# A four-level cascade of attention and feed-forward blocks over eight batches

A Trainium2 kernel in raw Bass, and a series of changes to it. Each change is traced through the code, then its result is given.

The kernel runs eight batches through four attention levels with 16 heads in four groups; levels 1 and 2 are followed by feed-forward blocks. For each group PE forms scores in the two `MX` banks, Vector reduces them to negated row maxima in `nm`, and PE transposes `nm` so that ACT can copy the rows into `nmT`. PE then adds those shifts to the scores in the `SC` banks, ACT takes the exponential into `Pr`, and the `PV` banks collect the weighted values. Pool prepares mask rows, level 0 partial sums and powers, while SP loads and stores. Counting semaphores such as `mx_done`, `nmT_ready`, `p_ready` and `s_msk` order the engines, each with a fixed number of increments per batch.

## The inputs

The reference program's inputs, by name, type and shape:

~~~text
x: float32 [8, 128, 256]
ctx_2048: float32 [8, 128, 256]
mask_BxS2_ik0: int32 [8, 128]
mask_BxS2_bf1: bool [8, 128]
mask_Bx1x2048_bf1: bool [8, 1, 256]
L0_xattn_Wqkv0: float32 [3072, 128]
L0_xattn_Wqkv1: float32 [3072, 128]
L0_xattn_Winj0: float32 [3072, 128]
L0_xattn_Winj1: float32 [3072, 128]
L0_xattn_Wo: float32 [128, 1024]
L0_xattn_bo: float32 [128]
L0_xattn_r_w_bias: float32 [16, 64]
L1_xattn_q_w: float32 [256, 256]
L1_xattn_q_b: float32 [256]
L1_xattn_kv_w: float32 [256, 512]
L1_xattn_kv_b: float32 [512]
L1_xattn_out_w: float32 [256, 256]
L1_xattn_out_b: float32 [256]
L1_xattn_postnorm_w: float32 [256]
L1_xattn_mlp_w1: float32 [256, 1024]
L1_xattn_mlp_b1: float32 [1024]
L1_xattn_mlp_w2: float32 [1024, 256]
L1_xattn_mlp_b2: float32 [256]
L2_xattn_ln1_w: float32 [256]
L2_xattn_ln1_b: float32 [256]
L2_xattn_q_w: float32 [256, 256]
L2_xattn_q_b: float32 [256]
L2_xattn_k_w: float32 [256, 256]
L2_xattn_k_b: float32 [256]
L2_xattn_v_w: float32 [256, 256]
L2_xattn_v_b: float32 [256]
L2_xattn_cproj_w: float32 [256, 256]
L2_xattn_cproj_b: float32 [256]
L2_xattn_ln2_w: float32 [256]
L2_xattn_ln2_b: float32 [256]
L2_xattn_fc_w: float32 [256, 1024]
L2_xattn_fc_b: float32 [1024]
L2_xattn_proj_w: float32 [1024, 256]
L2_xattn_proj_b: float32 [256]
L3_xattn_Wq: float32 [128, 128]
L3_xattn_bq: float32 [128]
L3_xattn_Wk: float32 [128, 128]
L3_xattn_bk: float32 [128]
L3_xattn_Wv: float32 [128, 128]
L3_xattn_bv: float32 [128]
~~~

## The kernel

This version passes the check below. Parts that the changes do not touch are left out, as marked.

~~~python
from contextlib import ExitStack
import concourse.bass as bass
from concourse import mybir
from concourse.alu_op_type import AluOpType as ALU
F32 = mybir.dt.float32
BF16 = mybir.dt.bfloat16
I32 = mybir.dt.int32
U8 = mybir.dt.uint8
ACT = mybir.ActivationFunctionType
AX_X = mybir.AxisListType.X
P = 128
B = 8
D = 256
NH = 16
HG = 4
NG = NH // HG
NQKV = 3 * NH * 64
NEG = -(2.0 ** 100)
GELU_C = 0.7978845608028654
GELU_A = 0.044715
COLS = {}
for _name, _n in (("bo", 1), ("rwb", 8), ("qb1", 2), ("kb1", 2), ("b1", 8), ("qb2", 2), ("kb2", 2),
                  ("fcb", 8), ("bq", 1), ("bk", 1), ("pw", 2), ("ln1w", 2), ("ln1b", 2), ("ln2w", 2), ("ln2b", 2)):
    COLS[_name] = (sum(n for _, n in COLS.values()), _n)
NCOLS = sum(n for _, n in COLS.values())
ROWS = {}
# ... lines 27 to 29 left out
NROWS = sum(n for _, n in ROWS.values())
STEPS = {0: 4, 1: 2, 2: 1, 3: 4}
SC_BASE = {0: 0, 1: 16, 2: 24, 3: 28}
SC_N = 44
PV_BASE = {0: 0, 1: 10, 2: 14, 3: 18}
PV_N = 20
MX_UNITS = [(L, g, u) for L in (0, 1) for g in range(NG) for u in [*range(STEPS[L]), "T"]]
MX_UNITS += [(2, 0, 0), (2, 1, 0), (2, 0, "T"), (2, 2, 0), (2, 3, 0), (2, 2, "T")]
MX_UNITS += [(3, g, u) for g in range(NG) for u in [*range(STEPS[3]), "T"]]
MX_N = len(MX_UNITS)
SHIFTS = [(L, g) for L, g, u in MX_UNITS if u == "T"]
SHIFT_N = len(SHIFTS)
N_MSK = 7
V_STEPS = 8 + 2 + 8 * 2 + 4
P_STEPS = 7
F_STEPS = 7
PROJ = [f"qp{i}" for i in range(4)] + [f"kp{i}" for i in range(4)] + [f"vp{i}" for i in range(4)]
BODY = ["wo", "kp0", "kp1", "kp2", "q1", "k1", "v1", "v1c", "qp0", "o1", "qp1", "oT", "vp0", "m0", "m1", "k2",
        "vp1", "w2", "qp2", "v2", "yT", "vp2", "q2", "kp3", "o2", "k3", "yT2", "v3", "n0", "n1", "vp3", "w4",
        "q3", "qp3"]
LAST = [u for u in BODY if u not in PROJ]
TAKEN = {"wo": ("x0", 1, 1),
# ... lines 52 to 57 left out
def build(nc, z_in, ctxT_in, ctx_in, mask1, mask2, mask3, w0, wo, w1qk, w1v, w1o, w1a, w1b,
          w2qkv, w2o, w2a, w2b, w3, cols_in, rows_in, ident_in, hmask_in, sel_in, out):
    with ExitStack() as stack:
        def sb(name, shape, dt=F32):
            return stack.enter_context(nc.sbuf_tensor(name, shape, dt))
        def ps(name):
            return stack.enter_context(nc.psum_tensor(name, [P, 512], F32))
        def sem(name):
            return stack.enter_context(nc.semaphore(name))
        MX = [ps(f"MX{i}") for i in range(2)]
        SC = [ps(f"SC{i}") for i in range(2)]
        PV = [ps(f"PV{i}") for i in range(2)]
        GP = [ps(f"GP{i}") for i in range(2)]
        W0 = sb("W0", [P, 6, 4, 512])
        WO = sb("WO", [P, 8, P])
# ... lines 73 to 77 left out
        WA = sb("WA", [P, 2, 1024])
        WB = sb("WB", [P, 8, D])
        W3 = sb("W3", [P, 3, P])
        cols = sb("cols", [P, NCOLS])
        rows = sb("rows", [P, NROWS])
        ident = sb("ident", [P, P])
        identb = sb("identb", [P, P], BF16)
        hmask = sb("hmask", [P, 8 + 16])
        sel = sb("sel", [P, 2 * HG, P], BF16)
        ones = sb("ones", [P, 64])
        stat0 = sb("stat0", [P, 20])
        work = sb("work", [P, 3 * HG * D])
        sel32 = work[:, 0:2 * HG * P].rearrange("p (h k) -> p h k", k=P)
        A0 = work[:, 0:8 * D].rearrange("p (c l) -> p c l", l=D)
        Q12 = work[:, 0:NH * P].rearrange("p (h l) -> p h l", l=P)
        Q3 = work[:].rearrange("p (h l) -> p h l", l=D)
        X, T, G = (work[:, 1024 * i:1024 * i + 1024] for i in range(3))
        zP = sb("zP", [P, D])
        uP = sb("uP", [P, D])
# ... lines 97 to 100 left out
        K0 = sb("K0", [P, 8, D])
        K0b = sb("K0b", [P, 2, 2, D], BF16)
        Qb = sb("Qb", [P, 2, HG, D], BF16)
        V0 = sb("V0", [P, 2, 1024])
        Pr = sb("Pr", [P, 4, 512])
        Psum = sb("Psum", [P, 2, 512])
        nm = sb("nm", [P, 2, 2, HG], BF16)
        nmT = sb("nmT", [P, 2, D], BF16)
        U3 = sb("U3", [P, NG, D])
        x0, lat, junk, rec = (U3[:, i, :] for i in range(4))
        K1 = sb("K1", [P, 2, D])
        K1b = sb("K1b", [P, 2, D], BF16)
        V1 = sb("V1", [P, 2, NH, 32])
# ... lines 114 to 147 left out
        scratch = nc.dram_tensor("scratch", [P, NG, D], F32, kind="Internal").ap()
        def col(name, i=0):
            return cols[:, COLS[name][0] + i:COLS[name][0] + i + 1]
        def colrange(name, a, b):
            return cols[:, COLS[name][0] + a:COLS[name][0] + b]
# ... lines 153 to 156 left out
            sem(n) for n in ("ld_proj", "ld_cols", "ld_par", "ld_rows", "ld_wo", "ld_w1", "ld_w2", "ld_w3", "ld_mlp", "ld_ctx",
                             "ld_res", "ld_msk", "ld_c3", "st_u3", "st_out"))
        const_p, const_v = sem("const_p"), sem("const_v")
        mx_full = [sem(f"mx_full{i}") for i in range(2)]
        gp_full = [sem(f"gp_full{i}") for i in range(2)]
        sc_full, pv_done, den_done = sem("sc_full"), sem("pv_done"), sem("den_done")
        mx_done, nmT_ready, p_ready, ps_ready = (
            sem(n) for n in ("mx_done", "nmT_ready", "p_ready", "ps_ready"))
        (s_Q0, s_Qb, s_K0, s_V0, s_A0, s_x0, s_x0T, s_var0, s_pow0, s_latT, s_lat, s_hT, s_Qx, s_K1, s_K1b, s_V1, s_K2,
         s_K2b, s_V2, s_K3, s_K3b, s_v3, s_V3, s_Ax, s_U3) = (sem("s_" + n) for n in (
             "Q0", "Qb", "K0", "V0", "A0", "x0", "x0T", "var0", "pow0", "latT", "lat", "hT", "Qx", "K1", "K1b", "V1", "K2",
             "K2b", "V2", "K3", "K3b", "v3", "V3", "Ax", "U3"))
        (s_res1, s_res2, s_xa, s_ssq, s_var, s_pow, s_xb, s_oT, s_X, s_sq, s_T, s_th, s_G, s_x1, s_x3) = (
            sem("s_" + n) for n in ("res1", "res2", "xa", "ssq", "var", "pow", "xb", "oT", "X", "sq", "T", "th",
# ... lines 171 to 177 left out
        def is_last(b):
            return isinstance(b, int) and b == B - 1
        class Order:
            def __init__(self, names, base, b):
                self.names, self.base, self.b = names, base, b
            def at(self, name):
                n = self.names.index(name)
                return n % 2, self.base + n // 2
# ... lines 186 to 202 left out
        def mx_bank_taken(b, n):
            L, g, u = MX_UNITS[n - 2]
            k = b - 1 if n < 2 else b
            if u == "T":
                return nmT_ready, SHIFT_N * k + SHIFTS.index((L, g)) + 1
            return mx_done, SC_N * k + SC_BASE[L] + g * STEPS[L] + u + 1
        def pv_bank_taken(b, m):
# ... lines 210 to 216 left out
            return s_U3, 2 * k + m - PV_BASE[3] + 1
        def wait(eng, s, value):
            if isinstance(value, int) and value <= 0:
                return
            eng.wait_ge(s, value)
# ... lines 222 to 224 left out
            def begin(self, b):
                self.b, self.n = b, 0
            def wait(self, *waits):
                for s, v in waits:
                    wait(self.eng, s, v)
                wait(self.eng, self.s, self.b * self.per_batch + self.n)
                self.eng.tensor_tensor(self.scratch, half[:], half[:], ALU.add).then_inc(self.s, 1)
                self.n += 1
            def end(self):
                assert self.n == self.per_batch, self.n
# ... lines 235 to 237 left out
            def begin(self, b):
                self.b, self.n = b, 0
# ... lines 240 to 246 left out
            def end(self):
                assert self.n == self.per_batch, self.n
        def shifts(b, L, g):
            return SHIFT_N * b + SHIFTS.index((L, g // 2 * 2 if L == 2 else g)) + 1
# ... lines 251 to 255 left out
        def order_of_maxima(L):
            steps = STEPS[L]
            before = [[] for _ in range(NG * steps + 1)]
            if L == 2:
                before[-1], before[0], before[1] = [(0, 0), (1, 0), (0, "T"), (2, 0)], [(3, 0)], [(2, "T")]
                return before
            for _, g, u in (unit for unit in MX_UNITS if unit[0] == L):
                at = g * steps - 1 if u == "T" else g * steps + u - steps - 1
                before[max(at, -1)].append((g, u))
            return before
        EARLY = {11: 2, 12: 2, 13: 1, 14: 1}
        def early_maxima(n):
            units = order_of_maxima(0)[-1]
            if n is None:
                return units
            at = sum(count for m, count in EARLY.items() if m < n)
            return units[at:at + EARLY.get(n, 0)]
# ... lines 273 to 280 left out
        def _(sp):
# ... lines 282 to 286 left out
            for i in range(6):
# ... lines 288 to 290 left out
                if i == 2:
                    sp.dma_start(ident[:], ident_in).then_inc(ld_par, 16)
                    sp.dma_start(hmask[:], hmask_in).then_inc(ld_par, 16)
                    sp.dma_start(sel32, sel_in).then_inc(ld_par, 16)
            sp.dma_start(WO[:], wo).then_inc(ld_wo, 16)
            sp.dma_start(rows[:], rows_in.to_broadcast([P, NROWS])).then_inc(ld_rows, 16)
            for dst, src in ((W1QK, w1qk), (W1V, w1v), (W1O, w1o)):
                sp.dma_start(dst[:], src).then_inc(ld_w1, 16)
            load_mlp(w1a, w1b)
            for dst, src in ((W2QKV, w2qkv), (W2O, w2o)):
                sp.dma_start(dst[:], src).then_inc(ld_w2, 16)
            sp.dma_start(W3[:], w3).then_inc(ld_w3, 16)
            def store_batch(b):
                sp.wait_ge(s_o3, b + 1)
                sp.dma_start(out[b], C3[:, 3, :]).then_inc(st_out, 16)
            def body(b):
                wait(sp, s_V3, b)
                sp.dma_start(hT[:, :, 0:P], ctxT_in[b]).then_inc(ld_ctx, 16)
                sp.dma_start(uC[:], ctx_in[b]).then_inc(ld_ctx, 16)
                wait(sp, s_x0, b)
                sp.dma_start(zR[:], z_in[b]).then_inc(ld_res, 16)
                wait(sp, s_msk, N_MSK * b)
                sp.dma_start(m1row[0:1, :], mask1[b]).then_inc(ld_msk, 16)
                sp.dma_start(m1col[:], mask1[b].rearrange("o p -> p o")).then_inc(ld_msk, 16)
                sp.dma_start(m2row[0:1, :], mask2[b]).then_inc(ld_msk, 16)
                sp.dma_start(m2col[:], mask2[b].rearrange("o p -> p o")).then_inc(ld_msk, 16)
                sp.dma_start(m3row[:], mask3[b].to_broadcast([P, D])).then_inc(ld_msk, 16)
                for c in range(2):
                    sp.dma_start(m3col[:, c:c + 1], mask3[b][:, c * P:c * P + P].rearrange("o p -> p o"))\
                        .then_inc(ld_msk, 16)
                if not is_last(b):
                    for s in (s_Q0, s_K0, s_V0):
# ... lines 323 to 343 left out
        def _(pe):
            def project(name, o, k):
                bank, n = o.at(name)
                i = int(name[-1])
                if name in ("qp0", "kp0"):
                    pe.wait_ge(ld_proj, 32 * k + 32)
                if n >= 1 if isinstance(n, int) else True:
                    pe.wait_ge(*o.bank_taken(name))
                if name[0] in "qk":
                    for c in range(2):
                        piece, at = divmod((2 * i + c + (8 if name[0] == "k" else 0)) * P, 512)
                        pe.wait_ge(ld_w0[piece], 16)
                        for s in range(2):
                            dst = GP[bank][:, c * D + s * P:c * D + s * P + P]
                            pe.matmul(dst, W0[:, piece, 2 * s, at:at + P], zP[:, s * P:s * P + P],
                                      start=True, stop=False)
                            mm = pe.matmul(dst, W0[:, piece, 2 * s + 1, at:at + P], uP[:, s * P:s * P + P],
                                           start=False, stop=True)
                else:
                    s, w = divmod(i, 2)
                    pe.wait_ge(ld_w0[4 + w], 16)
                    pe.matmul(GP[bank][:], zP[:, s * P:s * P + P], W0[:, 4 + w, 2 * s, :], start=True, stop=False)
                    mm = pe.matmul(GP[bank][:], uP[:, s * P:s * P + P], W0[:, 4 + w, 2 * s + 1, :],
                                   start=False, stop=True)
                mm.then_inc(gp_full[bank], 1)
            def maxima_pass(b, L, Kb, mrow, ready):
                steps = STEPS[L]
                halves = 2 if L in (0, 3) else 1
                def ready_group(g):
                    pe.wait_ge(s_Qb, 16 * b + 4 * L + g + 1)
                    if g == 0:
                        for s, v in ready:
                            pe.wait_ge(s, v)
                    if L == 0:
                        pe.wait_ge(s_K0, 4 * b + g + 1)
                def maxima(g, u):
                    n = MX_UNITS.index((L, g, u))
                    dst = MX[n % 2]
                    wait(pe, *mx_bank_taken(b, n))
                    if mrow is not None:
                        keys = mrow.shape[1]
                        pe.matmul(dst[:].rearrange("p (a k) -> p a k", k=keys), sel[:, 0, :],
                                  mrow.unsqueeze(1).to_broadcast([P, 512 // keys, keys]), start=True, stop=False,
                                  skip_group_check=True)
                    if L in (0, 3):
                        parts = [(HG * g + u, s) for s in range(2)]
                    else:
                        per = HG // steps
                        parts = [(HG * g + per * u + j, 0) for j in range(per)]
                    w = 512 // len(parts)
                    for j, (h, s) in enumerate(parts):
                        mm = pe.matmul(dst[:, j * w:j * w + w], Qb[:, g % 2, h % HG, s * P:s * P + P], Kb(h),
                                       start=mrow is None, stop=True, skip_group_check=True)
                    mm.then_inc(mx_full[n % 2], 1)
                def shift_rows(g):
                    n = MX_UNITS.index((L, g, "T"))
                    rows_out = MX[n % 2][:].bitcast(BF16)
                    wait(pe, *mx_bank_taken(b, n))
                    pe.wait_ge(mx_done, SC_N * b + SC_BASE[L] + (g + (2 if L == 2 else 1)) * steps)
                    if L == 2:
                        mm = pe.transpose(rows_out[0:8, 0:P], nm[:, g // 2].rearrange("p s k -> p (s k)"), identb[:])
                    else:
                        for s in range(halves):
                            mm = pe.transpose(rows_out[0:4, s * P:s * P + P], nm[:, g % 2, s, :], identb[:])
                    mm.then_inc(mx_full[n % 2], 1)
                def make(g, u):
                    if u == "T":
                        shift_rows(g)
                    else:
                        if u == 0:
                            ready_group(g)
                        maxima(g, u)
                return make
            def attention(b, o, L, make, K, Qf, V, v_ready, between=None, beside=None, amid=None):
                steps = STEPS[L]
                def scores(g, u):
                    n = SC_BASE[L] + g * steps + u
                    heads, kc, w = unit_heads(L, g, u)
                    wait(pe, p_ready, SC_N * b + n - 1)
                    if u == 0:
                        pe.wait_ge(nmT_ready, shifts(b, L, g))
                    for j, h in enumerate(heads):
                        dst = SC[n % 2][:, j * w:j * w + w]
                        which, shift = (sel[:, h % 8, :], g // 2) if L == 2 else (sel[:, h % HG, :], g % 2)
                        pe.matmul(dst, which, nmT[:, shift, 0:w], start=(j == 0), stop=False, skip_group_check=True)
                    pe.matmul(SC[n % 2][:].rearrange("p (h l) -> p h l", l=w), K(heads[0])[:, kc * P:kc * P + P],
                              Qf(heads[0], len(heads)), start=False, stop=True, skip_group_check=True)\
                        .then_inc(sc_full, 1)
                def pv(g, u):
                    n = SC_BASE[L] + g * steps + u
                    heads, kc, w = unit_heads(L, g, u)
                    m = PV_BASE[L] + {0: 2 * g + u // 2, 3: g // 2}.get(L, g)
                    pe.wait_ge(p_ready, SC_N * b + n + 1)
                    if (kc == 0 if L == 0 else u == 0 and (L < 3 or g % 2 == 0)):
                        wait(pe, *pv_bank_taken(b, m))
                    at = w * (g % 2) if L == 3 else 0
                    for j, h in enumerate(heads):
# ... lines 441 to 448 left out
                def denominator(c):
                    pe.wait_ge(ps_ready, 8 * b + c + 1)
                    for j in range(2):
                        mm = pe.matmul(PV[c % 2][64 * j:64 * j + 64, D:2 * D], ones[:],
# ... lines 453 to 493 left out
            def maxima0(b):
                return maxima_pass(b, 0, lambda h: K0b[:, h // HG % 2, h // 2 % 2, :], None, [])
            def body(b):
                o = order_of(b)
                def fill(*names):
                    if not is_last(b):
                        for name in names:
                            project(name, o, b + 1)
                def begin(name, *ready):
                    bank, n = o.at(name)
                    pe.wait_ge(*o.bank_taken(name))
                    for s, v in ready:
                        pe.wait_ge(s, v)
                    return GP[bank], gp_full[bank]
# ... lines 508 to 533 left out
                def mlp_out(name, which):
                    g, full = begin(name)
                    for f in range(8):
                        if f % 4 == 0:
                            pe.wait_ge(s_G, 4 * b + 2 * which + f // 4 + 1)
                        mm = pe.matmul(g[:, 0:D], G[:, f * P:f * P + P], WB[:, f, :], start=(f == 0), stop=(f == 7))
                    mm.then_inc(full, 1)
# ... lines 541 to 550 left out
                def v1(name, kc):
                    g, full = begin(name)
                    for c in range(2):
                        mm = pe.matmul(g[:, 0:D], hT[:, c, kc * P:kc * P + P], W1V[:, c, :],
                                       start=(c == 0), stop=(c == 1))
                    mm.then_inc(full, 1)
                v1("v1", 1)
                def amid1():
                    wait(pe, *pv_bank_taken(b, 9))
                    for c in range(2):
                        mm = pe.transpose(PV[1][:, c * P:c * P + P], hT[:, c, P:D], ident[:])
# ... lines 562 to 579 left out
                for c in range(2):
                    mm = pe.matmul(g[:, 0:D], hT[:, c, 0:P], W2QKV[:, 2, c, :], start=(c == 0), stop=(c == 1))
                mm.then_inc(full, 1)
                transpose_pair("yT", xb, (s_xb, 3 * b + 2))
                fill("vp2")
# ... lines 585 to 590 left out
                g, full = begin("k3", (ld_w3, 16))
                pe.matmul(g[:, 0:D], W3[:, 1, :], uC[:], start=True, stop=True).then_inc(full, 1)
                transpose_pair("yT2", xb, (s_xb, 3 * b + 3))
                g, full = begin("v3")
                for kc in range(2):
                    mm = pe.matmul(g[:, kc * P:kc * P + P], uC[:, kc * P:kc * P + P], W3[:, 2, :],
                                   start=True, stop=True, skip_group_check=True)
                mm.then_inc(full, 1)
                mlp_in("n0", (s_oT, 3 * b + 3), (ld_mlp, 64 * b + 64))
                mlp_in("n1")
                fill("vp3")
                mlp_out("w4", 1)
                g, full = begin("q3", (s_x3, b + 1))
                pe.matmul(g[:, 0:D], W3[:, 0, :], x3[:], start=True, stop=True).then_inc(full, 1)
                make = maxima_pass(b, 3, lambda h: K3b[:], b3row[:], [(s_K3b, b + 1)])
                make0 = None if is_last(b) else maxima0(b + 1)
                def beside(n):
                    if make0:
                        for unit in early_maxima(n):
                            make0(*unit)
                attention(b, o, 3, make, lambda h: K3[:], lambda h, n: Q3[:, h % 12:h % 12 + n, :], lambda h, kc: V3[:, kc, h, :],
                          (s_V3, b + 1), beside=beside, amid=lambda: fill("qp3"))
            for name in PROJ:
                project(name, prologue, 0)
            pe.wait_ge(const_v, 2)
            pe.wait_ge(const_p, 1)
            pe.wait_ge(ld_par, 48)
# ... lines 618 to 621 left out
        def _(act):
            def take(o, name):
                bank, n = o.at(name)
                act.wait_ge(gp_full[bank], n + 1)
                return GP[bank]
            def project(name, o):
                g = take(o, name)
                i = int(name[-1])
                if name[0] == "k":
                    act.activation(K0[:, 2 * i:2 * i + 2, :].rearrange("p c l -> p (c l)"), g[:], ACT.Copy)\
                        .then_inc(s_K0, 1)
                else:
                    s, w = divmod(i, 2)
                    act.activation(V0[:, s, w * 512:w * 512 + 512], g[:], ACT.Copy).then_inc(s_V0, 1)
            def shift_rows(b, L, g):
                n = MX_UNITS.index((L, g, "T"))
                w = D if L in (0, 3) else P
                act.wait_ge(mx_full[n % 2], b * (MX_N // 2) + n // 2 + 1)
                rows, ring = (8, g // 2) if L == 2 else (4, g % 2)
                act.activation(nmT[0:rows, ring, 0:w], MX[n % 2][:].bitcast(BF16)[0:rows, 0:w], ACT.Copy)\
                    .then_inc(nmT_ready, 1)
            def cast(b, L, g):
                j = 4 * L + g - 2
                k, j = (b - 1, j + 16) if j < 0 else (b, j)
                wait(act, mx_done, SC_N * k + SC_BASE[j // 4] + (j % 4 + 1) * STEPS[j // 4])
                dst = Qb[:, g % 2]
                if L == 0:
                    act.wait_ge(s_K0, 4 * b + g + 1)
                    act.activation(K0b[:, g % 2], K0[:, 2 * g:2 * g + 2, :], ACT.Copy)
                    act.wait_ge(s_Q0, 4 * b + g + 1)
                    src = Q0[:, HG * g:HG * g + HG, :]
                elif L == 3:
                    act.wait_ge(s_Qx, 12 * b + 9 + g)
                    src = Q3[:, HG * (g % 3):HG * (g % 3) + HG, :]
                else:
                    act.wait_ge(s_Qx, 12 * b + 4 * (L - 1) + g + 1)
                    dst, src = Qb[:, g % 2, :, 0:P], Q12[:, HG * g:HG * g + HG, :]
                act.activation(dst, src, ACT.Copy).then_inc(s_Qb, 1)
            def early(b):
                return [lambda: cast(b, 0, 0), lambda: cast(b, 0, 1), lambda: shift_rows(b, 0, 0)]
            def attention(b, L, scale, after=None, amid=None, filling=None):
                steps = STEPS[L]
                def exp(n):
                    kc = unit_heads(L, *divmod(n, steps))[1]
                    n += SC_BASE[L]
                    act.wait_ge(sc_full, SC_N * b + n + 1)
                    wait(act, pv_done, SC_N * b + n - 3)
                    if 4 <= n < 20:
                        act.wait_ge(ps_ready, 8 * b + (n - 4) // 2 + 1)
                    bias = {0: 0.0, 1: bcol[:, kc:kc + 1], 2: bcol[:, 2:3], 3: bcol[:, 3 + kc:4 + kc]}[L]
                    act.activation(Pr[:, n % 4, :], SC[n % 2][:], ACT.Exp, bias=bias, scale=scale)\
                        .then_inc(p_ready, 1)
                if L != 0:
                    if L != 3:
                        cast(b, L, 0)
                    if amid:
                        amid()
                    cast(b, L, 1)
                    if L == 2:
                        cast(b, L, 2)
                        cast(b, L, 3)
                    shift_rows(b, L, 0)
                    if L == 1:
                        cast(b, L, 2)
                    if filling:
                        filling()
                for n in range(NG * steps):
                    for g, u in order_of_maxima(L)[n]:
                        if u == "T":
                            shift_rows(b, L, g)
                    exp(n)
                    g, u = divmod(n + steps + 3, steps)
                    if L != 2 and u == 0 and 2 <= g < NG:
                        cast(b, L, g)
                    if after:
                        after(n)
# ... lines 698 to 712 left out
            def body(b):
                o = order_of(b)
                def fill(*names):
                    if not is_last(b):
                        for name in names:
                            project(name, o)
# ... lines 719 to 744 left out
                act.wait_ge(s_xa, 2 * b + 1)
                act.activation(junk, xa[:], ACT.Square, accum_out=stat[:, 0:1]).then_inc(s_ssq, 1)
                turned("oT", "pw")
                fill("vp0")
# ... lines 749 to 761 left out
                def sums(i):
                    act.wait_ge(pv_done, SC_N * b + SC_BASE[3] + 8 * i + 8)
                    wait(act, st_u3, 16 * b)
                    act.activation(U3[:, 2 * i:2 * i + 2, :].rearrange("p g i -> p (g i)"), PV[(PV_BASE[3] + i) % 2][:],
                                   ACT.Copy).then_inc(s_U3, 1)
# ... lines 767 to 774 left out
                for i, (src, func) in enumerate(((xm, ACT.Copy), (xm, ACT.Square), (m3, ACT.Copy))):
                    act.activation(junk3, src[:], func, accum_out=stat[:, 4 + i:5 + i]).then_inc(s_nst, 1)
                    act.wait_ge(s_nst, 3 * b + i + 1)
            for name in PROJ[4:]:
                project(name, prologue)
            act.wait_ge(const_v, 2)
            act.wait_ge(const_p, 1)
            act.wait_ge(ld_cols, 16)
            for step in early(0):
                step()
            every_batch(act, body)
            std3(B - 1)
        @block.vector
        def _(dve):
            chain = Chain(dve, v_step, V_STEPS)
            ending = Chain(dve, f_step, F_STEPS)
            apart = Apart(dve, gate[:, 1:2], v_apart, 11)
            def take(o, name):
                bank, n = o.at(name)
                dve.wait_ge(gp_full[bank], n + 1)
                return GP[bank]
            def project(name, o):
                g = take(o, name)
                i = int(name[-1])
                for r in range(2):
                    p = slice(64 * r, 64 * r + 64)
                    bias = colrange("rwb", 2 * i, 2 * i + 2)[p].unsqueeze(2).to_broadcast([64, 2, D])
                    ins = dve.tensor_tensor(Q0[p, 4 * i + r:4 * i + r + 3:2, :],
                                            g[p, :].rearrange("p (c l) -> p c l", c=2), bias, ALU.add)
                ins.then_inc(s_Q0, 1)
            def maxima(b, L, g, u):
                steps = STEPS[L]
                halves = 2 if L in (0, 3) else 1
                if u == "T":
                    return
                n = MX_UNITS.index((L, g, u))
                dve.wait_ge(mx_full[n % 2], b * (MX_N // 2) + n // 2 + 1)
                if halves == 2:
                    dst, a = nm[:, g % 2, :, u], 2
                elif L == 2:
                    dst, a = nm[:, g // 2, g % 2, :], HG
                else:
                    a = HG // steps
                    dst = nm[:, g % 2, 0, a * u:a * u + a]
                dve.tensor_reduce(dst, MX[n % 2][:].rearrange("p (a k) -> p a k", a=a), AX_X, ALU.max,
                                  negate=True).then_inc(mx_done, 1)
            def attention(b, L, after_step=None, amid=lambda: None):
                if L != 0:
                    for g, u in order_of_maxima(L)[-1]:
                        if (g, u) == (0, "T"):
                            amid()
                        maxima(b, L, g, u)
                for n in range(NG * STEPS[L]):
                    for unit in order_of_maxima(L)[n]:
                        maxima(b, L, *unit)
                    if after_step:
                        after_step(n)
            def quotient0(b, c):
                dve.wait_ge(den_done, 8 * b + c + 1)
                wait(dve, s_Ax, 8 * b) if c == 0 else dve.wait_ge(s_A0, 8 * b + c)
                chain.step(dve.reciprocal(rec, PV[c % 2][:, D:2 * D]))
                dve.tensor_tensor(A0[:, c, :], PV[c % 2][:, 0:D], rec, ALU.mult).then_inc(s_A0, 1)
            def quotient(b, L, g):
                bank = PV[(PV_BASE[L] + g) % 2][:, 0:P]
                used = NG * (L - 1) + g
                apart.wait((s_Ax, 8 * b + used) if used else (s_A0, 8 * b + 8),
                           (pv_done, SC_N * b + SC_BASE[L] + (g + 1) * STEPS[L]))
                chain.step(dve.stream_shuffle(den, bank, [16 + r % 16 for r in range(32)]))
                chain.step(dve.reciprocal(den, den))
                dve.tensor_tensor(Ax[:, g, :], bank, den, ALU.mult).then_inc(s_Ax, 1)
            def blocks12(o, name, bias):
                g = take(o, name)
                for i in range(NG):
                    dve.scalar_tensor_tensor(
# ... lines 849 to 851 left out
                        in1=hmask[:, HG * (i % 2):HG * (i % 2) + HG].unsqueeze(2).to_broadcast([P, HG, P]),
                        op0=ALU.add, op1=ALU.mult).then_inc(s_Qx, 1)
            def block3(b, o, i):
                g = take(o, "q3")
                at = HG * (i % 3)
                if i == 3:
                    dve.wait_ge(sc_full, SC_N * b + SC_BASE[3] + 4)
                k = HG * i + 8
                blocks = [(Q3[:, at:at + HG, :], s_Qx)]
                if i == 0:
                    dve.wait_ge(mx_done, SC_N * b + SC_BASE[2] + 3 * STEPS[2])
                    blocks.insert(0, (Qb[:, 0], s_Qb))
                for dst, s in blocks:
                    dve.scalar_tensor_tensor(
                        out=dst, in0=g[:, 0:D].unsqueeze(1).to_broadcast([P, HG, D]), scalar=col("bq"),
                        in1=hmask[:, k:k + HG].unsqueeze(2).to_broadcast([P, HG, D]),
                        op0=ALU.add, op1=ALU.mult).then_inc(s, 1)
            def mlp(b, o, names, bias, which):
                for i, name in enumerate(names):
                    g = take(o, name)
                    h = slice(512 * i, 512 * i + 512)
                    dve.tensor_tensor(X[:, h].rearrange("p (f k) -> p f k", k=P),
                                      g[:].rearrange("p (f k) -> p f k", k=P),
                                      colrange(bias, 4 * i, 4 * i + 4).unsqueeze(2).to_broadcast([P, 4, P]),
                                      ALU.add).then_inc(s_X, 1)
                for i in range(2):
                    h = slice(512 * i, 512 * i + 512)
                    dve.wait_ge(s_sq, 4 * b + 2 * which + i + 1)
                    dve.scalar_tensor_tensor(out=T[:, h], in0=T[:, h], scalar=1.0, in1=X[:, h], op0=ALU.add,
                                             op1=ALU.mult).then_inc(s_T, 1)
# ... lines 882 to 911 left out
            def body(b):
# ... lines 913 to 915 left out
                def fill(*names):
                    if not is_last(b):
                        for name in names:
                            project(name, o)
# ... lines 920 to 944 left out
                chain.step(ins)
                dve.tensor_scalar(stat0[:, 16:18], stat0[:, 13:16:2], 1e-5, None, ALU.add).then_inc(s_var0, 1)
                dve.wait_ge(s_pow0, b + 1)
                for c in range(2):
                    ins = dve.tensor_scalar(hT[:, c, P:D], g[:, c * P:c * P + P], stat0[:, 12 + 2 * c:13 + 2 * c],
                                            stat0[:, 18 + c:19 + c], ALU.subtract, ALU.mult)
                ins.then_inc(s_hT, 1)
                blocks12(o, "q1", "qb1")
                v1("v1", 1)
# ... lines 954 to 962 left out
                dve.wait_ge(s_res1, 2 * b + 1)
                dve.tensor_tensor(xa[:], g[:, 0:D], res1[:], ALU.add).then_inc(s_xa, 1)
                dve.wait_ge(s_ssq, b + 1)
                dve.tensor_scalar(stat[:, 1:2], stat[:, 0:1], 1.0 / D, 1e-6, ALU.mult, ALU.add).then_inc(s_var, 1)
                fill("qp1")
                dve.wait_ge(s_pow, 3 * b + 1)
                dve.wait_ge(s_xa, 2 * b + 1)
                dve.tensor_scalar(xb[:], xa[:], stat[:, 2:3], None, ALU.mult).then_inc(s_xb, 1)
                mlp(b, o, ("m0", "m1"), "b1", 0)
                g = take(o, "w2")
                dve.wait_ge(s_res2, 2 * b + 1)
                dve.scalar_tensor_tensor(out=x1[:], in0=g[:, 0:D], scalar=0.5, in1=res2[:], op0=ALU.mult,
                                         op1=ALU.add).then_inc(s_x1, 1)
                def meanwhile():
                    fill("qp2")
                    g = take(o, "v2")
                    dve.tensor_tensor(V2[:, :, 0:16], g[:, 0:D].rearrange("p (h d) -> p h d", d=16),
                                      row("vb2").rearrange("p (h d) -> p h d", d=16), ALU.add).then_inc(s_V2, 1)
                layer_norm(b, x1, (s_x1, b + 1), 2, meanwhile)
                blocks12(o, "q2", "qb2")
# ... lines 983 to 986 left out
                dve.wait_ge(s_res1, 2 * b + 2)
                dve.tensor_tensor(xa[:], g[:, 0:D], res1[:], ALU.add).then_inc(s_xa, 1)
                layer_norm(b, xa, (s_xa, 2 * b + 2), 3)
                g = take(o, "v3")
                dve.tensor_tensor(V3[:, :, :, 0:8], g[:, 0:D].rearrange("p (c h d) -> p c h d", c=2, d=8),
                                  row("bv").rearrange("p (h d) -> p h d", d=8).unsqueeze(1)
                                  .to_broadcast([P, 2, NH, 8]), ALU.add).then_inc(s_v3, 1)
                mlp(b, o, ("n0", "n1"), "fcb", 1)
                g = take(o, "w4")
                dve.wait_ge(s_res2, 2 * b + 2)
                dve.scalar_tensor_tensor(out=x3[:], in0=g[:, 0:D], scalar=0.5, in1=res2[:], op0=ALU.mult,
                                         op1=ALU.add).then_inc(s_x3, 1)
                block3(b, o, 0)
                def steps3(n):
                    if n == 0:
                        fill("qp3")
                    if n == 3:
                        block3(b, o, 3)
                    if not is_last(b):
                        for unit in early_maxima(n):
                            maxima(b + 1, 0, *unit)
# ... lines 1008 to 1014 left out
            dve.memset(V1[:], 1.0)
            dve.memset(V2[:], 1.0).then_inc(const_v, 1)
            dve.wait_ge(const_v, 1)
            dve.wait_ge(ld_cols, 16)
            for name in PROJ[:4]:
                project(name, prologue)
            dve.wait_ge(ld_par, 48)
            dve.tensor_copy(identb[:], ident[:])
            dve.tensor_copy(sel[:], sel32).then_inc(const_v, 1)
            for unit in early_maxima(None):
                maxima(0, 0, *unit)
            dve.wait_ge(ld_rows, 16)
            every_batch(dve, body)
            end3(B - 1)
            output3(B - 1)
        @block.gpsimd
        def _(pool):
            chain = Chain(pool, p_step, P_STEPS)
            apart = Apart(pool, gate[:, 0:1], p_apart, 4)
            def power(b, k):
                pool.wait_ge(s_var, 3 * b + k)
                pool.tensor_tensor(stat[:, 2:3], stat[:, 1:2], half[:], ALU.pow).then_inc(s_pow, 1)
            def body(b):
                chain.begin(b)
                apart.begin(b)
                for c in range(8):
                    if c == 4:
                        apart.wait((ld_msk, 112 * b + 112))
                        for dst, src, value in (
                                (b1row[0:1, 0:P], m1row[0:1, :], NEG), (b2row[0:1, :], m2row[0:1, :], NEG),
                                (b3row[0:1, :], m3row[0:1, :], NEG), (bcol[:, 0:1], m1col[:], NEG / 16),
                                (bcol[:, 2:3], m2col[:], NEG / 4), (bcol[:, 3:5], m3col[:], NEG * 8.0 ** -0.5)):
                            pool.tensor_scalar(dst, src, 0.0, value, ALU.is_equal, ALU.mult).then_inc(s_msk, 1)
                    n = 2 * c
                    pool.wait_ge(p_ready, SC_N * b + n + 2)
                    wait(pool, den_done, 8 * b + c - 1)
                    pool.tensor_tensor(Psum[:, c % 2, :], Pr[:, n % 4, :], Pr[:, (n + 1) % 4, :], ALU.add)\
                        .then_inc(ps_ready, 1)
                pool.wait_ge(s_var0, b + 1)
                pool.tensor_tensor(stat0[:, 18:20], stat0[:, 16:18], half[:].to_broadcast([P, 2]), ALU.pow)\
                    .then_inc(s_pow0, 1)
                pool.wait_ge(s_lat, b + 1)
                pool.tensor_tensor(res1[:], lat, row("ob1"), ALU.add).then_inc(s_res1, 1)
                pool.tensor_tensor(res2[:], lat, row("b2"), ALU.add).then_inc(s_res2, 1)
                apart.wait((s_o3, b))
                pool.tensor_scalar(m3[:], m3row[:], 0.0, None, ALU.add).then_inc(s_msk, 1)
                power(b, 1)
                power(b, 2)
                pool.wait_ge(s_x1, b + 1)
                pool.tensor_tensor(res1[:], x1[:], row("cb"), ALU.add).then_inc(s_res1, 1)
                power(b, 3)
                pool.tensor_tensor(res2[:], xa[:], row("pb"), ALU.add).then_inc(s_res2, 1)
                pool.wait_ge(s_x3, b + 1)
                pool.wait_ge(s_msk, N_MSK * (b + 1))
                pool.tensor_tensor(xm[:], x3[:], m3[:], ALU.mult).then_inc(s_xm, 1)
                pool.wait_ge(s_ninv, b + 1)
                chain.step(pool.tensor_tensor(stat3[:, 0:1], stat[:, 4:5], stat[:, 7:8], ALU.mult))
                chain.step(pool.tensor_tensor(stat3[:, 1:2], stat[:, 5:6], stat[:, 7:8], ALU.mult))
                chain.step(pool.tensor_tensor(stat3[:, 2:3], stat3[:, 0:1], stat3[:, 0:1], ALU.mult))
                chain.step(pool.tensor_tensor(stat3[:, 1:2], stat3[:, 1:2], stat3[:, 2:3], ALU.subtract), apart)
                chain.step(pool.tensor_scalar(stat3[:, 1:2], stat3[:, 1:2], 0.0, 1e-5, ALU.max, ALU.add))
                chain.step(pool.tensor_tensor(stat3[:, 1:2], stat3[:, 1:2], half[:], ALU.pow), apart)
                chain.step(pool.tensor_scalar(xn[:], xm[:], stat3[:, 0:1], stat3[:, 1:2], ALU.subtract, ALU.mult))
                pool.tensor_tensor(xn[:], xn[:], m3[:], ALU.mult).then_inc(s_xn, 1)
                chain.end()
                apart.end()
            pool.memset(b1row[:], 0.0)
            pool.memset(b2row[:], 0.0)
            pool.memset(b3row[:], 0.0)
            pool.memset(bcol[:], 0.0)
            pool.memset(half[:], -0.5)
            pool.memset(ones[:], 1.0).then_inc(const_p, 1)
            pool.wait_ge(const_p, 1)
            pool.wait_ge(ld_rows, 16)
            every_batch(pool, body)
def launch_constants(np):
    ident = np.eye(P, dtype=np.float32)
    p = np.arange(P)
    hmask = np.concatenate([p[:, None] // 16 == np.arange(8)[None], p[:, None] // 8 == np.arange(16)[None]], axis=1)
    sel = np.zeros((P, 2 * HG, P), np.float32)
    for h in range(2 * HG):
        sel[h, h] = 1.0
    return ident, hmask.astype(np.float32), sel
def kernel(**inputs):
    import numpy as np
    import concourse.bacc as bacc
    from concourse.bass_utils import run_bass_kernel_spmd
    a = {k: np.asarray(v) for k, v in inputs.items()}
    l1 = {k[9:]: v for k, v in a.items() if k.startswith("L1_")}
    l2 = {k[9:]: v for k, v in a.items() if k.startswith("L2_")}
    def chunks(w):
        return w.reshape(-1, P, w.shape[1]).transpose(1, 0, 2)
    def columns(v):
        return v.reshape(-1, P).T
# ... lines 1109 to 1142 left out
    args = [nc.dram_tensor(n, v.shape, mybir.dt.from_np(v.dtype), kind="ExternalInput").ap()
            for n, v in arrays.items()]
    out = nc.dram_tensor("out", (B, P, D), F32, kind="ExternalOutput").ap()
# ... lines 1146 to 1149 left out
~~~

## The check

Each version is built for the chip and then run in the instruction-level simulator with its race detector on. The run must end, and the outputs must be finite and agree with the reference within bounds. A version can fail by a data race (a PSUM bank conflict among them), a semaphore race, a deadlock, NaN or inf, wrong values, a read of memory that it has not written, or a refusal by the build. The simulator fills memory that was never written with NaN and refuses most reads of bytes that still belong to an earlier tile.

## Change 1, to the kernel above

~~~diff
--- before.py
+++ after.py
@@ -16,6 +16,7 @@
 NG = NH // HG
 NQKV = 3 * NH * 64
 NEG = -(2.0 ** 100)
+FAR = 3e38
 GELU_C = 0.7978845608028654
 GELU_A = 0.044715
 COLS = {}
@@ -104,6 +105,7 @@
         V0 = sb("V0", [P, 2, 1024])
         Pr = sb("Pr", [P, 4, 512])
         Psum = sb("Psum", [P, 2, 512])
+        unread = sb("unread", [P, 2, D], BF16)
         nm = sb("nm", [P, 2, 2, HG], BF16)
         nmT = sb("nmT", [P, 2, D], BF16)
         U3 = sb("U3", [P, NG, D])
@@ -602,7 +604,7 @@
                 mlp_out("w4", 1)
                 g, full = begin("q3", (s_x3, b + 1))
                 pe.matmul(g[:, 0:D], W3[:, 0, :], x3[:], start=True, stop=True).then_inc(full, 1)
-                make = maxima_pass(b, 3, lambda h: K3b[:], b3row[:], [(s_K3b, b + 1)])
+                make = maxima_pass(b, 3, lambda h: K3b[:], None, [(s_K3b, b + 1)])
                 make0 = None if is_last(b) else maxima0(b + 1)
                 def beside(n):
                     if make0:
@@ -788,7 +790,7 @@
         def _(dve):
             chain = Chain(dve, v_step, V_STEPS)
             ending = Chain(dve, f_step, F_STEPS)
-            apart = Apart(dve, gate[:, 1:2], v_apart, 11)
+            apart = Apart(dve, gate[:, 1:2], v_apart, 11 + 16)
             def take(o, name):
                 bank, n = o.at(name)
                 dve.wait_ge(gp_full[bank], n + 1)
@@ -808,7 +810,16 @@
                 if u == "T":
                     return
                 n = MX_UNITS.index((L, g, u))
-                dve.wait_ge(mx_full[n % 2], b * (MX_N // 2) + n // 2 + 1)
+                full = (mx_full[n % 2], b * (MX_N // 2) + n // 2 + 1)
+                if L == 3:
+                    apart.wait(full, (mx_done, SC_N * b + SC_BASE[3] + STEPS[3] * g + u))
+                    for s in range(2):
+                        ins = dve.tensor_tensor_reduce(out=unread[:, s, :], in0=MX[n % 2][:, s * D:s * D + D],
+                                                       in1=b3row[:], scale=-1.0, scalar=FAR, op0=ALU.add, op1=ALU.min,
+                                                       accum_out=nm[:, g % 2, s, u:u + 1])
+                    ins.then_inc(mx_done, 1)
+                    return
+                dve.wait_ge(*full)
                 if halves == 2:
                     dst, a = nm[:, g % 2, :, u], 2
                 elif L == 2:
@@ -1042,7 +1053,7 @@
                         apart.wait((ld_msk, 112 * b + 112))
                         for dst, src, value in (
                                 (b1row[0:1, 0:P], m1row[0:1, :], NEG), (b2row[0:1, :], m2row[0:1, :], NEG),
-                                (b3row[0:1, :], m3row[0:1, :], NEG), (bcol[:, 0:1], m1col[:], NEG / 16),
+                                (b3row[:], m3row[:], NEG), (bcol[:, 0:1], m1col[:], NEG / 16),
                                 (bcol[:, 2:3], m2col[:], NEG / 4), (bcol[:, 3:5], m3col[:], NEG * 8.0 ** -0.5)):
                             pool.tensor_scalar(dst, src, 0.0, value, ALU.is_equal, ALU.mult).then_inc(s_msk, 1)
                     n = 2 * c
@@ -1080,7 +1091,6 @@
                 apart.end()
             pool.memset(b1row[:], 0.0)
             pool.memset(b2row[:], 0.0)
-            pool.memset(b3row[:], 0.0)
             pool.memset(bcol[:], 0.0)
             pool.memset(half[:], -0.5)
             pool.memset(ones[:], 1.0).then_inc(const_p, 1)
~~~

The change moves level 3's key mask from a matmul into a `tensor_tensor_reduce` on the Vector engine, which reads `b3row` on all partitions, and drops that buffer's memset. Two things are to be checked: whether every Vector read of `b3row` is ordered after Pool's write of it for the same batch, and whether the `apart` and `mx_done` counts match the sixteen new steps.

At `c == 4` Pool runs `(b3row[:], m3row[:], NEG)`, which writes all 128 partitions from an `m3row` that `mask3[b].to_broadcast([P, D])` filled. Later in the same stream `power(b, 1)` takes `s_pow` to 3b + 1, and Vector passes `dve.wait_ge(s_pow, 3 * b + 1)` before level 3. The Trainium skill's page "GPSIMD Engine Reference" says that a core starts an instruction after finishing its share of the one before, and that completion needs all eight cores. That increment therefore follows every core's part of `b3row`. PE now gets `None` and reads none of it. The next batch's write follows a wait for `p_ready` at 44(b + 1) + 8, which needs every shift of batch b and so comes after its reads.

Level 3 has 4 groups of 4 units. Each calls `apart.wait` once and "T" units return earlier, so 16 calls meet the 16 added to the 11 that `end` checks. Only the second `tensor_tensor_reduce` of a unit increments `mx_done`, so a batch still gives 16 + 8 + 4 + 16 = 44. Unit (g, u) waits for 44b + 28 + 4g + u, exactly the increments ahead of it, since the next batch's early units start at step 11 and (3, 3) is taken at step 10. Scale -1 with `ALU.min` yields the negated maximum.

Verdict: it passes the check.

Result: the version passed the check.

## Change 2, on top of change 1

~~~diff
--- before.py
+++ after.py
@@ -1008,6 +1008,7 @@
                 dve.scalar_tensor_tensor(out=x3[:], in0=g[:, 0:D], scalar=0.5, in1=res2[:], op0=ALU.mult,
                                          op1=ALU.add).then_inc(s_x3, 1)
                 block3(b, o, 0)
+                dve.wait_ge(s_msk, N_MSK * (b + 1))
                 def steps3(n):
                     if n == 0:
                         fill("qp3")
@@ -1091,6 +1092,7 @@
                 apart.end()
             pool.memset(b1row[:], 0.0)
             pool.memset(b2row[:], 0.0)
+            pool.memset(b3row[:], 0.0)
             pool.memset(bcol[:], 0.0)
             pool.memset(half[:], -0.5)
             pool.memset(ones[:], 1.0).then_inc(const_p, 1)
~~~

The change makes the Vector engine wait for all of the batch's `s_msk` increments after `block3(b, o, 0)`, and restores the memset of `b3row`. Two things are to be checked: whether `N_MSK * (b + 1)` is reached without Pool needing later Vector work, and whether the memset of `b3row` is ordered before Pool's first `tensor_scalar` into it.

`s_msk` rises seven times a batch: six `tensor_scalar` instructions at `c == 4` and the one that fills `m3`. `N_MSK * (b + 1)` asks for all seven of batch b. The seventh stands before `power(b, 1)` in Pool's stream, and Vector has already passed `dve.wait_ge(s_pow, 3 * b + 1)`, ahead of `xb`, when it comes to `block3(b, o, 0)`. By the Trainium skill's page "GPSIMD Engine Reference", a core reaches an instruction after finishing its share of the earlier ones, and completion joins all eight. The seven increments are thus in place when Vector meets the new wait, and Pool needs nothing behind it.

`pool.memset(b3row[:], 0.0)` and the `tensor_scalar` into `b3row[:]` run on the same engine, and core k serves partitions 16k to 16k + 15 in both, in order. Between them stand `pool.memset(ones[:], 1.0).then_inc(const_p, 1)` and `pool.wait_ge(const_p, 1)`. `ones` spans 128 partitions, so a count of 1 has every core past the memset of `b3row` before `every_batch(pool, body)` begins. The mask then replaces the zeros on every partition.

Verdict: it passes the check.

Result: the version passed the check.

## Change 3, to the kernel above

~~~diff
--- before.py
+++ after.py
@@ -1080,7 +1080,6 @@
                 apart.end()
             pool.memset(b1row[:], 0.0)
             pool.memset(b2row[:], 0.0)
-            pool.memset(b3row[:], 0.0)
             pool.memset(bcol[:], 0.0)
             pool.memset(half[:], -0.5)
             pool.memset(ones[:], 1.0).then_inc(const_p, 1)
~~~

The change removes Pool's initial memset of `b3row` and leaves the other memsets as they are. Two things are to be checked: whether every partition of `b3row` that the mask matmul in `maxima_pass` reads has been written by some other instruction, and whether `const_p` still signals that the remaining constants are ready.

`maxima_pass(b, 3, lambda h: K3b[:], b3row[:], [(s_K3b, b + 1)])` hands `b3row[:]` over as `mrow`. The mask matmul takes it as `mrow.unsqueeze(1).to_broadcast([P, 512 // keys, keys])` with `keys` = 256, against `sel[:, 0, :]`, and contracts over 128 partitions. Pool's stream is printed from its first memset to its last step. Without the deleted line it writes the buffer in one place, `(b3row[0:1, :], m3row[0:1, :], NEG)`, which is partition 0. Partitions 1 to 127 have lost the zeros that the matmul takes in.

`const_p` is raised by the memset of `ones`, the last of the five that remain: `b1row`, `b2row`, `bcol`, `half` and `ones`. Pool's cores take them in order, so a count of 1 still stands for those constants.

The first reader is unit (3, 0, 0) of batch 0. Its matmul streams 127 partitions that were never written and hold NaN in the simulator. The selector's zeros do not shield the sum, because zero times NaN is NaN. The read of `b3row` is refused there.

Verdict: it reads memory that it has not written, or goes out of bounds.

Result: the version read memory that it had not written, or went out of bounds.

~~~text
RuntimeError: Attempt to read data for sbuf tensor b3row (id: 66) accessed memory that's partially uninitialized
~~~
